# PSUM tag choice for the query-side range computation (maximum and power-of-two scale) in the GNN attention kernel

A Trainium2 kernel in Tile, reviewed for correctness before it was run.

## The reference

~~~python
import numpy as np
import jax
import jax.numpy as jnp
def _softmax(x, axis=-1):
    return jax.nn.softmax(x, axis=axis)
def _gelu(x):
    return jax.nn.gelu(x, approximate=True)
def _silu(x):
    return jax.nn.silu(x)
def _sigmoid(x):
    return jax.nn.sigmoid(x)
def _layernorm(x, axis=-1, eps=1e-05):
    m = jnp.mean(x, axis=axis, keepdims=True)
    v = jnp.var(x, axis=axis, keepdims=True)
    return (x - m) / jnp.sqrt(v + eps)
def _scatter_add(tgt, idx, src, axis=0):
    return tgt.at[idx].add(src)
def _segment_sum(src, seg, n):
    return jax.ops.segment_sum(src, seg, n)
kernel_name = 'mk_gnn_preln_d1_gnn_r8_733625'
def setup_inputs(seed: int=0):
    np.random.seed(seed)
    _w = jnp.asarray
    def _rec_inputs():
        import jax
        import jax.numpy as jnp
        _gk = jax.random.key(seed)
        x = -0.0005963 + 1.001 * jax.random.normal(jax.random.fold_in(_gk, 1), (384, 1024), jnp.float32)
        _s = jax.random.randint(jax.random.fold_in(_gk, 2), (3072,), 0, 384, jnp.int32)
        _d = jax.random.randint(jax.random.fold_in(_gk, 3), (3072,), 0, 384, jnp.int32)
        _loop = jnp.arange(384, dtype=jnp.int32)
        src = jnp.concatenate([_s, _d, _loop])
        dst = jnp.concatenate([_d, _s, _loop])
        _o = jnp.argsort(dst, stable=True)
        src = src[_o]
        dst = dst[_o]
        edge_type_5 = jax.random.randint(jax.random.fold_in(_gk, 12), (6528,), 0, 5, jnp.int32)
        return (x, src, dst, edge_type_5)
    x, src, dst, edge_type_5 = _rec_inputs()
    def _L0_gnn_setup():
        import jax, jax.numpy as jnp
        import numpy as np
        N = 384
        E = 12288
        IN_F = 1024
        OUT_F = 1024
        H = 16
        D = OUT_F // H
        NUM_ETYPES = 4
        def _build_mask(edge_index, edge_type, edge_type_weights, dtype):
            src, dst = (edge_index[0], edge_index[1])
            w = jax.nn.softplus(edge_type_weights)
            mask = jnp.full((N, N), -jnp.inf, dtype=dtype)
            mask = mask.at[src, dst].set(w[edge_type - 1])
            diag = jnp.diagonal(mask)
            idx = jnp.arange(N)
            mask = mask.at[idx, idx].set(jnp.where(jnp.isneginf(diag), w[3], diag))
            return mask
        key = jax.random.key(seed)
        ks = jax.random.split(key, 20)
        p = lambda k, shape: jax.random.normal(k, shape, dtype=jnp.float32) * 0.02
        return {'x': jax.random.normal(ks[0], (N, IN_F), dtype=jnp.float32), 'edge_index': jax.random.randint(ks[1], (2, E), 0, N), 'edge_type': jax.random.randint(ks[2], (E,), 1, NUM_ETYPES + 1), 'edge_type_weights': jnp.ones((NUM_ETYPES,), jnp.float32) + 0.1 * jax.random.normal(ks[3], (NUM_ETYPES,), dtype=jnp.float32), 'wq': p(ks[4], (OUT_F, IN_F)), 'bq': p(ks[5], (OUT_F,)), 'wk': p(ks[6], (OUT_F, IN_F)), 'bk': p(ks[7], (OUT_F,)), 'wv': p(ks[8], (OUT_F, IN_F)), 'bv': p(ks[9], (OUT_F,)), 'wiq': p(ks[10], (OUT_F, OUT_F)), 'biq': p(ks[11], (OUT_F,)), 'wik': p(ks[12], (OUT_F, OUT_F)), 'bik': p(ks[13], (OUT_F,)), 'wiv': p(ks[14], (OUT_F, OUT_F)), 'biv': p(ks[15], (OUT_F,)), 'wo': p(ks[16], (OUT_F, OUT_F)), 'bo': p(ks[17], (OUT_F,))}
    _L0_gnn_all = _L0_gnn_setup()
    _L0_gnn_in = {k: v for k, v in _L0_gnn_all.items() if k in ('edge_type_weights', 'wq', 'bq', 'wk', 'bk', 'wv', 'bv', 'wiq', 'biq', 'wik', 'bik', 'wiv', 'biv', 'wo', 'bo')}
    del _L0_gnn_all
    return {'x': x, 'src': src, 'dst': dst, 'edge_type_5': edge_type_5, 'L0_gnn_edge_type_weights': _L0_gnn_in['edge_type_weights'], 'L0_gnn_wq': _L0_gnn_in['wq'], 'L0_gnn_bq': _L0_gnn_in['bq'], 'L0_gnn_wk': _L0_gnn_in['wk'], 'L0_gnn_bk': _L0_gnn_in['bk'], 'L0_gnn_wv': _L0_gnn_in['wv'], 'L0_gnn_bv': _L0_gnn_in['bv'], 'L0_gnn_wiq': _L0_gnn_in['wiq'], 'L0_gnn_biq': _L0_gnn_in['biq'], 'L0_gnn_wik': _L0_gnn_in['wik'], 'L0_gnn_bik': _L0_gnn_in['bik'], 'L0_gnn_wiv': _L0_gnn_in['wiv'], 'L0_gnn_biv': _L0_gnn_in['biv'], 'L0_gnn_wo': _L0_gnn_in['wo'], 'L0_gnn_bo': _L0_gnn_in['bo']}
def reference(x, src, dst, edge_type_5, L0_gnn_edge_type_weights, L0_gnn_wq, L0_gnn_bq, L0_gnn_wk, L0_gnn_bk, L0_gnn_wv, L0_gnn_bv, L0_gnn_wiq, L0_gnn_biq, L0_gnn_wik, L0_gnn_bik, L0_gnn_wiv, L0_gnn_biv, L0_gnn_wo, L0_gnn_bo):
    import jax
    import jax.numpy as jnp
    def _L0_gnn_ref(x, edge_index, edge_type, edge_type_weights, wq, bq, wk, bk, wv, bv, wiq, biq, wik, bik, wiv, biv, wo, bo):
        import jax, jax.numpy as jnp
        import numpy as np
        N = 384
        E = 12288
        IN_F = 1024
        OUT_F = 1024
        H = 16
        D = OUT_F // H
        NUM_ETYPES = 4
        def _build_mask(edge_index, edge_type, edge_type_weights, dtype):
            src, dst = (edge_index[0], edge_index[1])
            w = jax.nn.softplus(edge_type_weights)
            mask = jnp.full((N, N), -jnp.inf, dtype=dtype)
            mask = mask.at[src, dst].set(w[edge_type - 1])
            diag = jnp.diagonal(mask)
            idx = jnp.arange(N)
            mask = mask.at[idx, idx].set(jnp.where(jnp.isneginf(diag), w[3], diag))
            return mask
        q = x @ wq.T + bq
        k = x @ wk.T + bk
        v = x @ wv.T + bv
        q2 = (q @ wiq.T + biq).reshape(N, H, D).transpose(1, 0, 2)
        k2 = (k @ wik.T + bik).reshape(N, H, D).transpose(1, 0, 2)
        v2 = (v @ wiv.T + biv).reshape(N, H, D).transpose(1, 0, 2)
        mask = _build_mask(edge_index, edge_type, edge_type_weights, x.dtype)
        scale = 1.0 / np.sqrt(D).astype(np.float32)
        scores = jnp.einsum('hnd,hmd->hnm', q2, k2) * scale + mask[None]
        attn = jax.nn.softmax(scores, axis=-1)
        out = jnp.einsum('hnm,hmd->hnd', attn, v2)
        out = out.transpose(1, 0, 2).reshape(N, OUT_F)
        return out @ wo.T + bo
    edge_index = jnp.stack([src, dst])
    h = jnp.maximum(_layernorm(x, axis=-1), 0.0)
    x = x + _L0_gnn_ref(h, edge_index, edge_type_5, L0_gnn_edge_type_weights, L0_gnn_wq, L0_gnn_bq, L0_gnn_wk, L0_gnn_bk, L0_gnn_wv, L0_gnn_bv, L0_gnn_wiq, L0_gnn_biq, L0_gnn_wik, L0_gnn_bik, L0_gnn_wiv, L0_gnn_biv, L0_gnn_wo, L0_gnn_bo)
    return x
_drawn_inputs = setup_inputs
def setup_inputs(seed=0):
    import zlib
    import numpy as np
    out = dict(_drawn_inputs(seed))
    spreads = {}
    factors = {'L0_gnn_edge_type_weights': 61.398,
     'L0_gnn_wq': 8.0,
     'L0_gnn_bq': 8.0,
     'L0_gnn_wk': 8.0,
     'L0_gnn_bk': 64.0,
     'L0_gnn_bv': 7.187,
     'L0_gnn_wiq': 8.0,
     'L0_gnn_biq': 35.58,
     'L0_gnn_wik': 8.0,
     'L0_gnn_bik': 64.0,
     'L0_gnn_biv': 4.526,
     'L0_gnn_bo': 2.887}
    for name, (base, spread) in spreads.items():
        noise = np.random.default_rng([zlib.crc32(name.encode()), seed]).standard_normal(out[name].shape)
        drawn = base * np.exp(spread * noise) if base else spread * noise
        out[name] = jnp.asarray(drawn.astype(out[name].dtype))
    for name, factor in factors.items():
        out[name] = (out[name] * factor).astype(out[name].dtype)
    return out
~~~

## The kernel before

This version deadlocked:

~~~text
DeadlockException: Deadlock detected!
Tile s_1479 (needed by I-1480, InstMatmult from kernel.py::504) is waiting for a slot of tag 's' (without tag= or offset=, a tile's tag is its name) of pool 'psum' (bufs=4); all of that tag's slots are held by s_1084, s_1085, s_1086, s_1087.
If the tiles on a line above must be live at the same time, raise bufs= for their tag or give some of them another tag.
  line 856, in kernel: with tile.TileContext(nc) as tc:
~~~

~~~python
from contextlib import ExitStack
import concourse.bass as bass
import concourse.tile as tile
from concourse import mybir
from concourse.masks import make_identity
from concourse._compat import with_exitstack
F32 = mybir.dt.float32
F32R = mybir.dt.float32r
I32 = mybir.dt.int32
F16 = mybir.dt.float16
PSC = 32768.0
LN_PSC = 10.397207708399179
BF16 = mybir.dt.bfloat16
AF = mybir.ActivationFunctionType
OP = mybir.AluOpType
AX = mybir.AxisListType
N, D, NT, KT, NP = 384, 1024, 3, 8, 8
E = 6528
EC = E // 128
CELLS = N * N
EPS = 1e-5
@with_exitstack
def gnn_kernel(ctx: ExitStack, tc: tile.TileContext, x, edges, erows, etw, wq, wk, wv, wiq, wik, wiv, wo,
               bcol, bo, out):
    nc = tc.nc
    const = ctx.enter_context(tc.tile_pool(name="const", bufs=1))
    big = ctx.enter_context(tc.tile_pool(name="big", bufs=1))
    wpool = ctx.enter_context(tc.tile_pool(name="wpool", bufs=4))
    work = ctx.enter_context(tc.tile_pool(name="work", bufs=2))
    psum = ctx.enter_context(tc.tile_pool(name="psum", bufs=2, space=bass.MemoryType.PSUM))
    dram = ctx.enter_context(tc.tile_pool(name="dram", bufs=1, space=bass.MemoryType.DRAM))
    ctx.enter_context(tc.manual_schedule())
    ACT, DVE, POOL, SP = nc.scalar, nc.vector, nc.gpsimd, nc.sync
    EB = 6
    NTAB, RNG = 3, EC // 3
    JI = [0, 1, 3, 5, 8, 11, 14, RNG]
    WARM = (20, 6, 0)
    PRE, RATE, RATE2, AVLAG = 11.3, 2.72, 2.72, 6
    ON_POOL = {(j, 1) for j in range(24)}
    SUMS = {w: 1 for w in range(5, 16)}
    SUMS.update({w: 1 + w % 2 for w in range(16, 24)})
    SUMS.update({w: 1 for w in range(24, 32)})
    SUMS[24] = 2
    DETECTS = (0, 3, 6, 2, 2, 2, 4, 4, 4, 2, 2, 2, 2, 2, 2, 2)
    def bank(tag):
        return psum.tile([128, 512], F32, tag=tag, name=tag, bufs={"g": 3, "a": 1, "s": 4}[tag])
    def gtile(tag):
        return big.tile([128, 2, KT, N], F32R, tag=tag, name=tag)
    chunks = [("v", m) for m in range(8)] + [("q", m) for m in range(8)]
    chunks += [("iv", k) for k in range(8)] + [("k", m) for m in range(8)]
    for p in range(8):
        chunks += [("iq", p), ("ik", p)]
    chunks += [("o", k) for k in range(8)]
    W = {"v": wv, "q": wq, "k": wk, "iq": wiq, "ik": wik, "iv": wiv, "o": wo}
    raw, whl = {}, {}
    NCH = len(chunks)
    def load(w):
        if w >= NCH:
            return
        n, m = chunks[w]
        raw[w] = wpool.tile([128, D], F32, tag="raw", name="raw", bufs=4)
        nc.sync.dma_start(raw[w], W[n][m])
    def scaled(w):
        return w > 33 or w == 32
    def weight_scale(w):
        n = chunks[w][0]
        if n in ("iq", "ik"):
            return u_g[n[1]] if scaled(w) else None
        return {"iv": u_iv, "o": u_o}.get(n)
    def planes_of(w):
        if chunks[w][0] not in ("iv", "o"):
            whl[w] = [wpool.tile([128, D], F32R, tag="whl", name="whl", bufs=8) for _ in range(2)]
        else:
            t = wpool.tile([128, 2, D], F16, tag="whl", name="whl", bufs=8)
            whl[w] = [t[:, 0, :], t[:, 1, :]]
    def split_hi(w, dve=False):
        if w >= NCH:
            return
        planes_of(w)
        sc = weight_scale(w)
        hi = whl[w][0]
        if sc is not None:
            if dve:
                nc.vector.tensor_scalar(hi, raw[w], sc, None, op0=OP.mult)
            else:
                nc.scalar.activation(hi, raw[w], AF.Copy, scale=sc)
        elif dve:
            nc.vector.tensor_copy(hi, raw[w])
        else:
            nc.scalar.activation(hi, raw[w], AF.Copy)
    def split_lo(w, eng=None):
        if w < NCH:
            hi, lo = whl[w]
            sc = weight_scale(w)
            if sc is not None:
                hi = hi.bitcast(F32) if chunks[w][0] in ("iq", "ik") else hi
                nc.vector.scalar_tensor_tensor(lo, raw[w], sc, hi, op0=OP.mult, op1=OP.subtract)
            else:
                (eng or nc.vector).tensor_tensor(lo, raw[w], hi.bitcast(F32), OP.subtract)
    scans = [("iv", m, 1) for m in range(8)] + [("iq", m, 2) for m in range(8)] + [("ik", m, 3) for m in range(8)]
    scans += [("o", m, 4) for m in range(8)]
    scan, nscan = [big.tile([128, 3, D], F32, tag="g5", name="scan")], [0, 0]
    def scan_load(n):
        for i in range(nscan[0], min(nscan[0] + n, nscan[1] + 3, 32)):
            SP.dma_start(scan[0][:, i % 3, :], W[scans[i][0]][scans[i][1]])
            nscan[0] = i + 1
    def scan_sum(n):
        for i in range(nscan[1], min(nscan[1] + n, nscan[0])):
            x, (_, m, j) = scan[0][:, i % 3, :], scans[i]
            ACT.activation(x, x, AF.Abs, accum_out=l1[:, j, m:m + 1])
            nscan[1] = i + 1
    def power(t, u, src):
        nc.vector.tensor_reduce(t, src, axis=AX.X, op=OP.max)
        nc.vector.tensor_scalar(t.bitcast(I32), t.bitcast(I32), 0x7F800000, None, op0=OP.bitwise_and)
        nc.vector.tensor_scalar(t, t, 1.0e-30, 2.0 ** -14, op0=OP.max, op1=OP.mult)
        nc.vector.reciprocal(u, t)
    def bound(i, t, u, tag="g"):
        ps = bank(tag)
        nc.tensor.matmul(ps[:, 0:8], ones.to_broadcast([128, 128]), l1h[:, i, 0:8], start=True, stop=True)
        power(t, u, ps[:, 0:8])
    def split(w, lo_eng=None):
        split_hi(w)
        split_lo(w, lo_eng)
    G3 = gtile("g3")
    xall = G3.bitcast(F32).rearrange("p a k n -> p (a k n)")
    xt = [xall[:, t * D:(t + 1) * D] for t in range(NT)]
    xn = [xall[:, (NT + t) * D:(NT + t + 1) * D] for t in range(NT)]
    ert = work.tile([128, N], F32, tag="e", name="er", bufs=EB)
    er = ert[:, :2 * EC].bitcast(I32)
    for t in range(NT):
        nc.sync.dma_start(xt[t], x[t * 128:(t + 1) * 128, :])
    nc.sync.dma_start(er, erows)
    load(0)
    ed = const.tile([128, 3 * EC], I32, name="ed")
    nc.sync.dma_start(ed, edges)
    load(1)
    bc = const.tile([128, 48], F32, name="bc")
    nc.sync.dma_start(bc, bcol)
    ew = const.tile([128, 4], F32, name="ew")
    nc.sync.dma_start(ew, etw.partition_broadcast(128))
    ident = const.tile([128, 128], F32, name="ident")
    make_identity(nc, ident)
    upper = const.tile([128, 128], F32, name="upper")
    small = const.tile([128, 48], F32, name="small")
    epsc, sq, dump = (small[:, c:c + 1] for c in range(3))
    w8, vmax = small[:, 4:16], small[:, 16:24]
    t_v, u_v, t_iv, u_iv, t_v2, u_v2, t_o, u_o, t_sum, u_sum, t_out = (small[:, c:c + 1] for c in range(24, 35))
    ones = small[:, 36:37].bitcast(BF16)[:, 0:1]
    bias_ao = small[:, 40:48]
    l1 = const.tile([128, 5, 9], F32, name="l1")
    l1h = l1.bitcast(BF16).rearrange("p a (c two) -> p a c two", two=2)[:, :, :, 1]
    nc.vector.memset(epsc, EPS / 4)
    nc.scalar.activation(sq, epsc, AF.Sqrt)
    edge = const.tile([128, 4, EC], F32, name="edge")
    key, cnt, val = (edge[:, c, :] for c in range(3))
    idx = edge[:, 3, :].bitcast(I32)
    tmpe = ed.bitcast(F32).rearrange("p (a c) -> p a c", a=3)
    tabs = [dram.tile([CELLS + 128, 1], F32, name=f"tab{g}") for g in range(NTAB)]
    ma = const.tile([128, NT, N], F32, name="ma")
    krow = dram.tile([EC, 128], F32, name="krow")
    zero = work.tile([128, N], F32, tag="e", name="zero", bufs=EB)
    mbt = {}
    def mask_consts():
        nc.gpsimd.memset(upper, 1.0)
        nc.gpsimd.memset(ones, 1.0)
        nc.gpsimd.affine_select(upper, upper, pattern=[[1, 128]], compare_op=OP.is_gt, fill=0.0, base=0,
                                channel_multiplier=-1)
        nc.gpsimd.iota(dump.bitcast(I32), pattern=[[0, 1]], base=CELLS, channel_multiplier=1)
        nc.gpsimd.tensor_copy(w8[:, 8:9], dump.bitcast(I32))
        nc.gpsimd.memset(zero, 0.0)
    def mask_fill():
        nc.gpsimd.memset(ma, -3.0e38)
        for j in range(NT):
            nc.gpsimd.tensor_scalar(ma[:, j, j * 128:(j + 1) * 128], ident, 3.0e38, -3.0e38, op0=OP.mult, op1=OP.add)
    def table_clear(g):
        nc.sync.dma_start(tabs[g][:CELLS, :].rearrange("(j p m) o -> p j (m o)", p=128, m=N),
                          zero[:, None, :].to_broadcast([128, NT, N]))
    def mask_floats():
        nc.gpsimd.tensor_copy(ed.bitcast(F32), ed)
    def mask_keys():
        nc.gpsimd.tensor_scalar(tmpe[:, 0, :], tmpe[:, 0, :], float(N), None, op0=OP.mult)
        nc.gpsimd.tensor_tensor(key, tmpe[:, 0, :], tmpe[:, 1, :], OP.add)
    def softplus_a():
        nc.vector.tensor_scalar(w8[:, 0:4], ew, 0.0, None, op0=OP.max)
        nc.vector.scalar_tensor_tensor(w8[:, 4:8], ew, -1.0, ew, op0=OP.mult, op1=OP.min)
    def softplus_b():
        nc.scalar.activation(w8[:, 4:8], w8[:, 4:8], AF.Exp)
        nc.scalar.activation(w8[:, 4:8], w8[:, 4:8], AF.Ln, bias=1.0)
        nc.scalar.activation(sq, epsc, AF.Exp)
    def softplus_c():
        nc.vector.tensor_tensor(w8[:, 4:8], w8[:, 4:8], w8[:, 0:4], OP.add)
        nc.vector.tensor_scalar(w8[:, 4:8], w8[:, 4:8], 8.0, 1.0e-37, op0=OP.mult, op1=OP.max)
    def mask_values():
        t, ty = tmpe[:, 0, :], tmpe[:, 2, :]
        nc.gpsimd.tensor_scalar(val, ty, 0.0, w8[:, 7:8], op0=OP.is_equal, op1=OP.mult)
        for i in range(4):
            nc.gpsimd.tensor_scalar(t, ty, float(i + 1), w8[:, 4 + i:5 + i], op0=OP.is_equal, op1=OP.mult)
            nc.gpsimd.tensor_tensor(val, val, t, OP.add)
    krt = work.tile([128, N], F32, tag="e", name="kr", bufs=EB)
    kf = ert[:, :2 * EC]
    def key_rows():
        nc.gpsimd.tensor_copy(kf, er)
        nc.gpsimd.tensor_scalar(kf[:, :EC], kf[:, :EC], float(N), None, op0=OP.mult)
        nc.gpsimd.tensor_tensor(krt[:, :EC], kf[:, :EC], kf[:, EC:], OP.add)
        nc.sync.dma_start(krow.rearrange("c j -> (c j)").rearrange("(p e) -> p e", p=128), krt[:, :EC])
    rows = {}
    PA = 6
    sc_order = [r * RNG + j for j in range(RNG) for r in range(NTAB)]
    def parts(g):
        return [(r * RNG + g * PA, min(r * RNG + (g + 1) * PA, (r + 1) * RNG)) for r in range(NTAB)]
    krv = {}
    def key_load(g, s):
        if s == 0:
            t = work.tile([128, 2, NT, N], F32, tag="pt", name="rows")
            krv[g] = t.rearrange("p a k n -> p (a k n)")
        c0, c1 = parts(g)[s]
        dst = krv[g][:, s * PA * 128:(s * PA + c1 - c0) * 128]
        for c in range(c0, c1):
            rows[c] = krv[g][:, (s * PA + c - c0) * 128:(s * PA + c - c0 + 1) * 128]
        nc.sync.dma_start(dst, krow[c0:c1, :].rearrange("c j -> (c j)").partition_broadcast(128))
    def mask_base():
        for j in range(NT):
            d = work.tile([128, N], F32, tag="e", name="d", bufs=EB)
            nc.gpsimd.tensor_tensor(d[:, :128], ident, w8[:, 7:8].to_broadcast([128, 128]), OP.mult)
            blk = ma[:, j, j * 128:(j + 1) * 128]
            nc.gpsimd.tensor_tensor(blk, blk, d[:, :128], OP.add)
    def mask_detect(c):
        junk = work.tile([128, 128], mybir.dt.bfloat16, tag="junk", name="junk", bufs=2)
        nc.vector.scalar_tensor_tensor(junk, rows[c], key[:, c:c + 1], upper,
                                       op0=OP.is_equal, op1=OP.mult, accum_out=cnt[:, c:c + 1])
    def mask_index(j0, j1):
        k, n, i, t0 = (a.rearrange("p (r j) -> p r j", r=NTAB)[:, :, j0:j1] for a in (key, cnt, idx, tmpe[:, 0, :]))
        nc.vector.scalar_tensor_tensor(t0, n, 2.0 * CELLS, k, op0=OP.mult, op1=OP.add)
        nc.vector.tensor_scalar(i, t0, w8[:, 8:9], None, op0=OP.min)
    def mask_scatter(i):
        c = sc_order[i]
        nc.gpsimd.indirect_dma_start(out=tabs[c // RNG],
                                     out_offset=bass.IndirectOffsetOnAxis(ap=idx[:, c:c + 1], axis=0),
                                     in_=val[:, c:c + 1], in_offset=None)
    def mask_load(g):
        assert nsc[0] == EC
        if g % 2 == 0:
            mbt["t"] = work.tile([128, 2, NT, N], F32, tag="pt", name="mbs")
        mbt[g] = mbt["t"][:, g % 2, :, :]
        nc.gpsimd.dma_start(mbt[g], tabs[g][:CELLS, :].rearrange("(j p m) o -> p j (m o)", p=128, m=N))
    def mask_select(g):
        nc.vector.copy_predicated(ma, mbt[g].bitcast(I32), mbt[g])
    hT = gtile("g1")
    lnt = work.tile([128, N], F32, tag="e", name="lnt", bufs=EB)
    var, negm, root, vq, inv, rstd = (lnt[:, c:c + NT] for c in (4, 8, 12, 16, 20, 24))
    var = lnt[:, 1:2 * NT:2]
    rrow = work.tile([128, N], F32, tag="rb", name="rrow", bufs=2)
    def ln_bn(t, h):
        nc.vector.bn_stats(lnt[:, 30 + 12 * t + 6 * h:36 + 12 * t + 6 * h], xt[t][:, h * 512:(h + 1) * 512])
    def ln_mean(t):
        nc.vector.bn_aggr(lnt[:, 2 * t:2 * t + 2],
                          lnt[:, 30 + 12 * t:42 + 12 * t].rearrange("p (a b) -> p a b", a=2))
        if t < 2:
            nc.scalar.mul(negm[:, t:t + 1], lnt[:, 2 * t:2 * t + 1], -1.0)
    def ln_root():
        nc.scalar.activation(root, var, AF.Sqrt, bias=epsc, scale=0.25)
        nc.scalar.activation(vq, var, AF.Identity, bias=epsc, scale=0.25)
    def ln_rstd():
        nc.vector.reciprocal(inv, root)
        nc.vector.tensor_tensor(inv, inv, vq, OP.mult)
        nc.vector.tensor_tensor(root, root, inv, OP.add)
        nc.vector.reciprocal(rstd, root)
    def ln_row():
        ps = bank("s")
        for t in range(NT):
            nc.tensor.transpose(ps[:, t * 128:(t + 1) * 128], rstd[:, t:t + 1].to_broadcast([128, 128]), ident)
        nc.scalar.activation(rrow, ps[:, :N], AF.Copy)
    def ln_sub(t, c0, c1, eng):
        src, dst = xt[t][:, c0:c1], xn[t][:, c0:c1]
        if eng is nc.scalar:
            nc.scalar.activation(dst, src, AF.Identity, bias=negm[:, t:t + 1])
        elif eng is nc.gpsimd:
            nc.gpsimd.tensor_tensor(dst, src, lnt[:, 2 * t:2 * t + 1].to_broadcast([128, c1 - c0]), OP.subtract)
        else:
            nc.vector.tensor_scalar(dst, src, lnt[:, 2 * t:2 * t + 1], None, op0=OP.subtract)
    def ln_transpose(t):
        pss = []
        for half in range(2):
            ps = bank("s" if t < 2 else "ga"[half])
            for j in range(4):
                k = half * 4 + j
                nc.tensor.transpose(ps[:, j * 128:(j + 1) * 128], xn[t][:, k * 128:(k + 1) * 128], ident)
            pss.append(ps)
        return pss
    def ln_hi(t, half, ps, eng=None):
        hi = hT[:, 0, half * 4:half * 4 + 4, t * 128:(t + 1) * 128]
        if eng is None:
            nc.scalar.activation(hi, ps.rearrange("p (k n) -> p k n", k=4), AF.Relu)
        else:
            eng.tensor_scalar(hi, ps.rearrange("p (k n) -> p k n", k=4), 0.0, None, op0=OP.max)
    def ln_lo(t, half, ps):
        hi = hT[:, 0, half * 4:half * 4 + 4, t * 128:(t + 1) * 128]
        lo = hT[:, 1, half * 4:half * 4 + 4, t * 128:(t + 1) * 128]
        nc.vector.scalar_tensor_tensor(lo, ps.rearrange("p (k n) -> p k n", k=4), 0.0, hi.bitcast(F32),
                                       op0=OP.max, op1=OP.subtract)
    def warm(n):
        for i in range(n):
            ps = bank("g")
            nc.tensor.transpose(ps[:, :128], ident, ident)
    mask_consts()
    warm(WARM[0])
    ln_bn(0, 0)
    ln_bn(0, 1)
    ln_mean(0)
    ln_sub(0, 0, 512, nc.scalar)
    ln_sub(0, 512, D, nc.gpsimd)
    p0 = ln_transpose(0)
    warm(WARM[1])
    ln_bn(1, 0)
    ln_bn(1, 1)
    ln_mean(1)
    ln_sub(1, 0, 512, nc.scalar)
    ln_sub(1, 512, D, nc.gpsimd)
    ln_hi(0, 0, p0[0])
    ln_hi(0, 1, p0[1])
    key_rows()
    load(2)
    load(3)
    for s in range(NTAB):
        key_load(0, s)
    ln_bn(2, 0)
    ln_bn(2, 1)
    ln_mean(2)
    ln_sub(2, 0, 512, nc.vector)
    ln_sub(2, 512, D, nc.vector)
    p1 = ln_transpose(1)
    warm(WARM[2])
    ln_hi(1, 0, p1[0])
    ln_hi(1, 1, p1[1])
    p2 = ln_transpose(2)
    planes_of(0)
    for c in (slice(0, 512), slice(512, D)):
        ACT.activation(whl[0][0][:, c], raw[0][:, c], AF.Copy)
    for c in (slice(0, 512), slice(512, D)):
        POOL.tensor_tensor(whl[0][1][:, c], raw[0][:, c], whl[0][0][:, c].bitcast(F32), OP.subtract)
    load(4)
    ln_hi(2, 0, p2[0], nc.vector)
    ln_hi(2, 1, p2[1])
    ln_root()
    ln_lo(0, 0, p0[0])
    ln_lo(1, 0, p1[0])
    ln_lo(2, 0, p2[0])
    ln_lo(0, 1, p0[1])
    ln_lo(1, 1, p1[1])
    ln_lo(2, 1, p2[1])
    ln_rstd()
    softplus_a()
    mask_floats()
    split(1, nc.gpsimd)
    split_hi(2)
    softplus_b()
    mask_keys()
    def mm3(ps, lhi, llo, rhi, rlo, first, last):
        nc.tensor.matmul(ps, lhi, rhi, start=first, stop=False)
        nc.tensor.matmul(ps, lhi, rlo, start=False, stop=False)
        nc.tensor.matmul(ps, llo, rhi, start=False, stop=last)
    def colmm(ps, w, src, k):
        hi, lo = whl[w]
        mm3(ps[:, :N], hi[:, k * 128:(k + 1) * 128], lo[:, k * 128:(k + 1) * 128],
            src[:, 0, k, :], src[:, 1, k, :], k == 0, k == KT - 1)
    def evac(ps, hi, lo, bias):
        nc.scalar.activation(hi, ps[:, :N], AF.Identity, bias=bias)
        nc.vector.scalar_tensor_tensor(lo, ps[:, :N], bias, hi.bitcast(F32), op0=OP.add, op1=OP.subtract)
    def evac_row(ps, hi, lo, bias, then=None):
        f = work.tile([128, N], F32, tag="e", name="f", bufs=EB)
        nc.vector.tensor_tensor(f, ps[:, :N], rrow, OP.mult)
        nc.scalar.activation(hi, f, AF.Identity, bias=bias)
        post.append(lambda: nc.vector.scalar_tensor_tensor(lo, f, bias, hi.bitcast(F32), op0=OP.add, op1=OP.subtract))
        if then:
            post.extend(then)
    def evac_v(ps, m, bias):
        f = work.tile([128, N], F32, tag="e", name="f", bufs=EB)
        nc.vector.tensor_tensor(f, ps[:, :N], rrow, OP.mult)
        nc.scalar.activation(vF[:, m, :], f, AF.Identity, bias=bias)
        nc.scalar.activation(f, vF[:, m, :], AF.Abs, accum_out=l1[:, 0, m:m + 1])
    def v_planes(k):
        if 0 <= k < KT:
            nc.scalar.activation(vT[:, 0, k, :], vF[:, k, :], AF.Copy, scale=u_v)
            post.append(lambda: nc.vector.scalar_tensor_tensor(vT[:, 1, k, :], vF[:, k, :], u_v, vT[:, 0, k, :],
                                                               op0=OP.mult, op1=OP.subtract))
    w = 0
    pend, post = [], []
    def flush(last=False):
        while pend:
            pend.pop(0)()
        while last and post:
            post.pop(0)()
    def slot_head(w):
        if w > 0:
            split_hi(w + 2)
        v_planes(w - 9)
        if w != 1:
            flush()
        scan_sum(SUMS.get(w, 0))
        split_lo(w + 2)
        while post:
            post.pop(0)()
        load(w + 5)
        if w >= 3:
            scan_load(3)
    def bounds(w):
        if w == 8:
            bound(0, t_v, u_v)
        if w == 13:
            bound(1, t_iv, u_iv)
    def proj(src, dst, bidx, extra=None):
        nonlocal w
        for m in range(8):
            slot_head(w)
            ps = bank("g")
            if w == 0:
                al = (0, N)
                for a, b, ks, (n0, n1) in ((0, 0, range(KT), (0, 256)), (0, 0, range(KT), (256, N)),
                                           (1, 0, range(4), al), (0, 1, range(4), al), (1, 0, range(4, KT), al),
                                           (0, 1, range(4, KT), al)):
                    for k in ks:
                        nc.tensor.matmul(ps[:, n0:n1], whl[0][a][:, k * 128:(k + 1) * 128], src[:, b, k, n0:n1],
                                         start=(a == b == k == n0 == 0), stop=(b == 1 and k == KT - 1))
            else:
                for k in range(KT):
                    colmm(ps, w, src, k)
                    if w == 1 and k == 3:
                        ln_row()
                        flush()
                    if k == 6:
                        bounds(w)
                    if w == 26 and k == 3:
                        v2_scale()
                    if w == 25 and k == 3:
                        x_turn("q")
                    if w == 26 and k == 6:
                        g_scale("q")
            if dst is None:
                pend.append(lambda ps=ps, m=m: evac_v(ps, m, bc[:, bidx * 8 + m:bidx * 8 + m + 1]))
            else:
                pend.append(lambda ps=ps, m=m: evac_row(ps, dst[:, 0, m, :], dst[:, 1, m, :],
                                                        bc[:, bidx * 8 + m:bidx * 8 + m + 1],
                                                        [lambda: x_max("k", m, dst)] + [lambda: x_top("k")] * (m == 7)
                                                        if bidx == 1 else None))
            if extra:
                extra(m)
            w += 1
    def extra_v(m):
        detect(m)
    def detect(s):
        if s == 0:
            softplus_c()
            mask_values()
        if s < NTAB:
            table_clear(s)
        if 3 <= s < 6:
            key_load(1, s - 3)
        if 9 <= s < 12:
            key_load(2, s - 9)
        detects(DETECTS[s])
        if s >= 3:
            scatters(2)
    nde = [0]
    def detects(n):
        for i in range(nde[0], min(EC, nde[0] + n)):
            mask_detect(sc_order[i])
            if i + 1 == NTAB * JI[1]:
                mask_index(JI.pop(0), JI[0])
            nde[0] = i + 1
    def extra_q(m):
        if m == 5:
            mask_fill()
        detect(8 + m)
    nsc = [0]
    def scatters(n):
        for _ in range(n):
            if nsc[0] < EC:
                mask_scatter(nsc[0])
                nsc[0] += 1
    g2 = gtile("g2").rearrange("p a k n -> p (a k n)")
    vF = g2.bitcast(F32)[:, 0:KT * N].rearrange("p (k n) -> p k n", k=KT)
    vT = g2.bitcast(F16)[:, 2 * KT * N:].rearrange("p (a k n) -> p a k n", a=2, k=KT)
    proj(hT, None, 2, extra_v)
    qT = gtile("g3")
    proj(hT, qT, 0, extra_q)
    cols = const.tile([128, 64], F32, name="cols")
    ncol = [0]
    def col(n=1):
        c = ncol[0]
        ncol[0] += n
        return cols[:, c:c + n]
    GI = {"q": 2, "k": 3}
    amax, top, t_g, u_g = ({n: col(w) for n in "qk"} for w in (8, 1, 1, 1))
    ba = {n: col(8) for n in "qk"}
    cc, nscale, smx, jk8 = col(), col(), col(), col(8)
    SMALL = 2.0 ** -10
    def x_max(n, k, src):
        DVE.tensor_reduce(amax[n][:, k:k + 1], src[:, 0, k, :].bitcast(F32), axis=AX.X, op=OP.max,
                          apply_absolute_value=True)
    def x_top(n):
        DVE.tensor_reduce(top[n], amax[n], axis=AX.X, op=OP.max)
    def x_turn(n):
        ps = bank("s")
        nc.tensor.transpose(ps[:, :128], top[n].to_broadcast([128, 128]), ident)
        DVE.tensor_reduce(top[n], ps[:, :128], axis=AX.X, op=OP.max)
    def bias_sums():
        for n in "qk":
            b = bc[:, 24:32] if n == "q" else bc[:, 32:40]
            ACT.activation(jk8, b, AF.Abs, accum_out=l1[:, GI[n], 8:9])
    def g_scale(n):
        ps = bank("s")
        nc.tensor.matmul(ps[:, 0:9], ones.to_broadcast([128, 128]), l1h[:, GI[n], :], start=True, stop=True)
        DVE.tensor_reduce(smx, ps[:, 0:8], axis=AX.X, op=OP.max)
        DVE.scalar_tensor_tensor(smx, smx, top[n], ps[:, 8:9], op0=OP.mult, op1=OP.add)
        DVE.tensor_scalar(t_g[n].bitcast(I32), smx.bitcast(I32), 0x7F800000, None, op0=OP.bitwise_and)
        DVE.tensor_scalar(t_g[n], t_g[n], SMALL, 2.0 ** -14, op0=OP.max, op1=OP.mult)
        DVE.reciprocal(u_g[n], t_g[n])
        DVE.tensor_scalar(ba[n], bc[:, 24:32] if n == "q" else bc[:, 32:40], u_g[n], None, op0=OP.mult)
    def common_scale():
        DVE.tensor_tensor(cc, u_g["q"], u_g["k"], OP.mult)
        DVE.reciprocal(nscale, cc)
        DVE.tensor_scalar(nscale, nscale, -0.125, None, op0=OP.mult)
    def mask_scale(j):
        DVE.tensor_scalar(ma[:, j, :], ma[:, j, :], cc, -3.0e38, op0=OP.mult, op1=OP.max)
    vhl = {}
    accs = [bank("ssssag"[i]) for i in range(6)]
    for k in range(8):
        slot_head(w)
        hi, lo = whl[w]
        for t in range(NT):
            for h in range(2):
                mm3(accs[t * 2 + h], vT[:, 0, k, t * 128:(t + 1) * 128], vT[:, 1, k, t * 128:(t + 1) * 128],
                    hi[:, h * 512:(h + 1) * 512], lo[:, h * 512:(h + 1) * 512], k == 0, k == KT - 1)
        bounds(w)
        detects(2)
        scatters(2)
        if k == 0:
            mask_base()
        x_max("q", k, qT)
        w += 1
    def v2_early():
        tv = work.tile([128, 512], F32, tag="tv", name="tv", bufs=1)
        nc.scalar.activation(tv, accs[5], AF.Copy)
        accs[5] = tv
    def v2_max(i):
        nc.vector.tensor_reduce(vmax[:, i:i + 1], accs[i], axis=AX.X, op=OP.max, apply_absolute_value=True)
    def v2_top():
        nc.vector.tensor_tensor(u_sum, u_v, u_iv, OP.mult)
        nc.vector.tensor_tensor(t_sum, t_v, t_iv, OP.mult)
        nc.vector.tensor_scalar(bias_ao, bc[:, 40:48], u_sum, None, op0=OP.mult)
        nc.vector.tensor_reduce(vmax[:, 6:7], bias_ao, axis=AX.X, op=OP.max, apply_absolute_value=True)
        nc.vector.tensor_reduce(t_v2, vmax[:, 0:7], axis=AX.X, op=OP.max)
    def v2_scale():
        ps = bank("g")
        nc.tensor.transpose(ps[:, :128], t_v2.to_broadcast([128, 128]), ident)
        power(t_v2, u_v2, ps[:, :128])
        nc.vector.tensor_scalar(bias_ao, bias_ao, u_v2, 0.5, op0=OP.mult, op1=OP.mult)
        nc.vector.scalar_tensor_tensor(t_out, t_v2, 2.0, t_sum, op0=OP.mult, op1=OP.mult)
    def v2_evac(i):
        t, h = divmod(i, 2)
        hi, lo = (vhl["t"][:, t, h * 8:h * 8 + 8, s, :] for s in range(2))
        a = accs[i].rearrange("p (a b) -> p a b", a=8)
        nc.scalar.activation(hi, a, AF.Copy, scale=u_v2)
        post.append(lambda: nc.vector.scalar_tensor_tensor(lo, a, u_v2, hi, op0=OP.mult, op1=OP.subtract))
    def extra_k(m):
        if m == 0:
            pend.extend((lambda i=i: v2_max(i)) for i in (3, 4))
            pend.append(v2_top)
        if m == 2:
            vhl["t"] = big.tile([128, NT, 2 * NP, 2, 64], F16, tag="g4", name="vhl")
        if 2 <= m < 5:
            pend.extend((lambda i=i: v2_evac(i)) for i in ((5, 0), (1, 2), (3, 4))[m - 2])
        scatters(2)
        if m >= 5:
            mask_load(m - 5)
    v2_early()
    for i in (5, 0, 1, 2):
        v2_max(i)
    kT = gtile("g2")
    x_top("q")
    bias_sums()
    proj(hT, kT, 1, extra_k)
    flush(True)
    g1 = gtile("g1").rearrange("p a k n -> p (a k n)")
    aoT = g1.bitcast(F16)[:, :2 * KT * N].rearrange("p (a k n) -> p a k n", a=2, k=KT)
    res = g1.bitcast(F32)[:, KT * N:].rearrange("p (a n) -> p a n", a=NT)
    xb = [res[:, t, :] for t in range(NT)]
    bob = scan[0][:, 2, :]
    W0, WO, J = w, NCH - 8, 24
    qk2, gps, oacc, ptv = {}, {}, {}, []
    sps, es, sts, pls, avs, sums, rb = {}, {}, {}, {}, {}, {}, {}
    rrd = dram.tile([8, 2 * N], F32, name="rrd")
    TERMS = ((0, 0), (1, 0), (0, 1))
    OT = [(0, 0, 512), (0, 512, D), (1, 0, 512), (1, 512, D), (2, 0, 512), (2, 512, 768), (2, 768, D)]
    tasks = {}
    def task(name, eng, dur, fn, deps=(), lag=0.2):
        tasks[name] = (eng, dur, fn, [d for d in deps if d in tasks], lag)
    def pt_setup():
        for _ in range(2):
            f = work.tile([128, 2 * NT * N], F32, tag="pt", name="pt").bitcast(F16)
            ptv.extend(f[:, j * 6 * N:(j + 1) * 6 * N].rearrange("p (c n) -> p c n", c=6) for j in range(2))
    def chunk_mm(c, k):
        if k == 0:
            gps[c] = bank("g")
        colmm(gps[c], c, qT if chunks[c][0] == "iq" else kT, k)
    def qk_hi(c):
        n, p = chunks[c]
        g = n[1]
        t = qk2[g, p] = work.tile([128, 2, N], F16, tag=g + "2", name=g + "2", bufs=3)
        if scaled(c):
            ACT.activation(t[:, 0, :], gps[c][:, :N], AF.Identity, bias=ba[g][:, p:p + 1])
        else:
            f = fq[c] = work.tile([128, N], F32, tag="f", name="f", bufs=2)
            ACT.activation(f, gps[c][:, :N], AF.Identity, bias=ba[g][:, p:p + 1], scale=u_g[g])
            ACT.activation(t[:, 0, :], f, AF.Copy)
    fq = {}
    def qk_lo(c):
        n, p = chunks[c]
        t = qk2[n[1], p]
        ps = gps.pop(c)
        if scaled(c):
            DVE.scalar_tensor_tensor(t[:, 1, :], ps[:, :N], ba[n[1]][:, p:p + 1], t[:, 0, :],
                                     op0=OP.add, op1=OP.subtract)
        else:
            DVE.tensor_tensor(t[:, 1, :], fq[c], t[:, 0, :], OP.subtract)
    def do_S(j):
        p, t = divmod(j, 3)
        q, k = qk2["q", p], qk2["k", p]
        sps[j] = [bank("s"), bank("s")]
        for i, (a, b) in enumerate(((0, 0), (0, 1), (1, 0))):
            for o in range(2):
                r = slice(o * 64, o * 64 + 64)
                nc.tensor.matmul(sps[j][o][:, :N], q[r, a, t * 128:(t + 1) * 128], k[r, b, :],
                                 start=(i == 0), stop=(i == 2))
    def do_ttr(j, o):
        if o == 0:
            sts[j] = work.tile([128, 2], F32, tag="st", name="st", bufs=5)
            es[j] = {}
            if j % 3 == 0:
                sums[j // 3] = work.tile([128, 12], F32, tag="sm", name="sm", bufs=3)
        es[j][o] = work.tile([128, N], F32, tag="e", name="e", bufs=EB)
        DVE.tensor_tensor_reduce(es[j][o], sps[j][o][:, :N], ma[:, j % 3, :], nscale, 3.0e38, OP.add, OP.min,
                                 sts[j][:, o:o + 1])
        if o == 1:
            DVE.tensor_scalar(sts[j], sts[j], LN_PSC, None, op0=OP.add)
    def do_exp(j, o):
        p, t = divmod(j, 3)
        c = 3 * o + t
        ACT.activation(es[j][o], es[j][o], AF.Exp, bias=sts[j][:, o:o + 1], scale=-1.0, accum_out=sums[p][:, c:c + 1])
    def do_hi(j, o):
        pls[j, o] = work.tile([128, 2, N], F16, tag="pp", name="pp", bufs=PB)
        ACT.activation(pls[j, o][:, 0, :], es[j][o], AF.Copy)
    def do_lo(j, o, eng):
        eng.tensor_tensor(pls[j, o][:, 1, :], es[j][o], pls[j, o][:, 0, :], OP.subtract)
    def do_turn(j, o):
        p, t = divmod(j, 3)
        SP.dma_start_transpose(ptv[(2 * p + o) % 4][:, :, t * 128:(t + 1) * 128],
                               pls.pop((j, o)).rearrange("p a n -> p (a n)"))
    def do_row(p):
        SP.dma_start(rrd[p].rearrange("(c p) -> p c", p=128), sums[p][:, 6:12])
        t = rb[p] = work.tile([128, N], F32, tag="rb", name="rb", bufs=2)
        for o in range(2):
            SP.dma_start(t[o * 64:o * 64 + 64, :], rrd[p, o * N:(o + 1) * N].partition_broadcast(64))
    def do_av(p):
        ps = avs[p] = bank("a")
        for k in range(3):
            for j, (sv, sp) in enumerate(TERMS):
                for o in range(2):
                    h = 2 * p + o
                    nc.tensor.matmul(ps[o * 64:o * 64 + 64, :N], vhl["t"][:, k, h, sv, :], ptv[h % 4][:, 3 * sp + k, :],
                                     start=(k == 0 and j == 0), stop=(k == 2 and j == 2))
    def ao_f(p):
        DVE.scalar_tensor_tensor(rb[p], avs.pop(p)[:, :N], 0.5, rb[p], op0=OP.mult, op1=OP.mult)
    def ao_hi(p):
        ACT.activation(aoT[:, 0, p, :], rb[p], AF.Identity, bias=bias_ao[:, p:p + 1])
    def ao_lo(p):
        DVE.scalar_tensor_tensor(aoT[:, 1, p, :], rb.pop(p), bias_ao[:, p:p + 1], aoT[:, 0, p, :],
                                 op0=OP.add, op1=OP.subtract)
    def omm(a, k):
        t, c0, c1 = OT[a]
        if k == 0:
            oacc[a] = bank("g" if a < 3 else "s")
        hh, ll = (z[:, c0:c1] for z in whl[WO + k])
        mm3(oacc[a][:, :c1 - c0], aoT[:, 0, k, t * 128:(t + 1) * 128], aoT[:, 1, k, t * 128:(t + 1) * 128],
            hh, ll, k == 0, k == KT - 1)
    def finish(a):
        t, c0, c1 = OT[a]
        y = xb[t][:, c0:c1]
        DVE.scalar_tensor_tensor(y, oacc[a][:, :c1 - c0], t_out, y, op0=OP.mult, op1=OP.add)
        SP.dma_start(out[t * 128:(t + 1) * 128, c0:c1], y)
    def residual(i):
        t, h = divmod(i, 2)
        c = slice(h * 512, h * 512 + 512)
        POOL.tensor_tensor(xb[t][:, c], xb[t][:, c], bob[:, c], OP.add)
    def out_bound():
        bound(4, t_o, u_o, "a")
        DVE.tensor_tensor(t_out, t_out, t_o, OP.mult)
    def k_scale():
        g_scale("k")
        common_scale()
    PB = 6
    freed, tiles = {}, []
    for c in range(W0 - 4, NCH):
        tiles += [c] * (1 if c >= WO else 2)
    for c in range(W0, NCH):
        i = tiles.index(c) + (c < WO) - 8
        freed[c] = tiles[i] if i >= 0 else -1
    def planes_tasks(c):
        if c >= W0 + 5:
            task(("load", c), "SP", 0.1, lambda: load(c), [("lo", c - 4), ("load", c - 1)], 3.5)
        if c >= W0 + 2:
            task(("hi", c), "ACT", 0.95 if c < WO else 1.04, lambda: split_hi(c),
                 [("load", c), ("hi", c - 1), ("mm", freed[c], KT - 1)])
            task(("lo", c), "DVE", 1.2, lambda: split_lo(c), [("hi", c)])
    task("sel0", "DVE", 1.27, lambda: mask_select(0))
    task("x_k", "PE", 0.3, lambda: x_turn("k"), (), 0.6)
    task("g_k", "PE", 0.1, k_scale, ["x_k"], 2.4)
    task("g_kd", "DVE", 2.0, lambda: None, ["x_k"])
    task("sel1", "DVE", 1.27, lambda: mask_select(1), ["sel0"])
    task("sel2", "DVE", 1.27, lambda: mask_select(2), ["sel1"])
    for t in range(NT):
        task(("ms", t), "DVE", 0.33, lambda t=t: mask_scale(t), ["sel2", "g_k"])
    task("pt", "SP", 0.0, pt_setup, ["sel2"])
    for t in range(NT):
        task(("xb", t), "SP", 0.1, lambda t=t: SP.dma_start(xb[t], x[t * 128:(t + 1) * 128, :]), (), 3)
    task("bob", "SP", 0.1, lambda: SP.dma_start(bob, bo.partition_broadcast(128)), (), 3)
    for p in range(8):
        for n in ("iq", "ik"):
            c = W0 + 2 * p + (n == "ik")
            planes_tasks(c)
            for k in range(KT):
                task(("mm", c, k), "PE", 0.51, lambda c=c, k=k: chunk_mm(c, k), [("lo", c), ("qlo", c - 3)] if k == 0 else [])
            task(("qhi", c), "ACT", 0.56 if scaled(c) else 0.97, lambda c=c: qk_hi(c),
                 [("mm", c, 7), "g_k" if n == "ik" else "", ("S", 3 * p - 7)])
            task(("qlo", c), "DVE", 0.53, lambda c=c: qk_lo(c), [("qhi", c)])
        for j in range(3 * p, 3 * p + 3):
            t = j % 3
            task(("S", j), "PE", 0.56, lambda j=j: do_S(j),
                 [("qlo", W0 + 2 * p), ("qlo", W0 + 2 * p + 1), ("ttr", j - 2, 0), ("ttr", j - 2, 1)])
            for o in range(2):
                task(("ttr", j, o), "DVE", 0.54 + 0.1 * o, lambda j=j, o=o: do_ttr(j, o),
                     [("S", j), ("lo", j - 3, o), ("ms", j), ("ttr", j, 0) if o else "", ("row", p - 3)])
            for o in range(2):
                task(("exp", j, o), "ACT", 0.6, lambda j=j, o=o: do_exp(j, o), [("ttr", j, 1)])
                task(("ehi", j, o), "ACT", 0.41, lambda j=j, o=o: do_hi(j, o),
                     [("exp", j, o)] + [("turn", j - 3, a) for a in range(2)])
                e = POOL if (j, o) in ON_POOL else DVE
                task(("lo", j, o), "POOL" if e is POOL else "DVE", 1.0 if e is POOL else 0.55,
                     lambda j=j, o=o, e=e: do_lo(j, o, e), [("ehi", j, o)])
                task(("turn", j, o), "SP", 0.7, lambda j=j, o=o: do_turn(j, o), [("lo", j, o), ("av", p - 2), "pt"], 2.0)
        task(("rec", p), "DVE", 0.11, lambda p=p: DVE.reciprocal(sums[p][:, 6:12], sums[p][:, 0:6]),
             [("exp", j, o) for j in range(3 * p, 3 * p + 3) for o in range(2)])
        task(("row", p), "SP", 0.3, lambda p=p: do_row(p), [("rec", p), ("aolo", p - 2)], 6.0)
        if p == 0:
            task("ob", "PE", 0.1, out_bound)
        task(("av", p), "PE", 1.66, lambda p=p: do_av(p),
             [("turn", j, o) for j in range(3 * p, 3 * p + 3) for o in range(2)] + [("aof", p - 1), "ob"])
        task(("aof", p), "DVE", 0.5, lambda p=p: ao_f(p), [("av", p), ("row", p)])
        task(("aohi", p), "ACT", 0.5, lambda p=p: ao_hi(p), [("aof", p)])
        task(("aolo", p), "DVE", 0.53, lambda p=p: ao_lo(p), [("aohi", p)])
    for i in range(6):
        task(("res", i), "POOL", 1.2, lambda i=i: residual(i), [("xb", i // 2), "bob", ("lo", 20, 1)])
    for k in range(8):
        planes_tasks(WO + k)
        for a in range(7):
            task(("o", a, k), "PE", 0.64 if a < 5 else 0.32, lambda a=a, k=k: omm(a, k),
                 [("lo", WO + k), ("aolo", k)] + ([("qlo", WO - 3 + a)] if a < 3 else [("ttr", J - 1 - (a < 5), a % 2)] if k == 0 else []))
            if k == 7:
                task(("fin", a), "DVE", 0.6, lambda a=a: finish(a), [("o", a, 7), ("res", 2 * OT[a][0] + (a > 4) + (a in (1, 3)))], 2.0)
    stream = [("mm", c, k) for c in range(W0, WO) for k in range(KT)]
    stream += [("o", a, k) for k in range(6) for a in range(3)]
    stream += [("o", a, k) for k in range(6) for a in range(3, 7)] + [("o", a, 6) for a in range(7)]
    first = int(PRE / 0.51)
    pe, cr = stream[:first], 0.0
    pe.insert(9, "x_k")
    pe.insert(13, "g_k")
    stream = stream[first:]
    for j in range(J + AVLAG + 1):
        if j < J:
            pe.append(("S", j))
        for half in range(2):
            cr += RATE / 2 if j < J else RATE2 / 2
            while cr > 0 and stream:
                cr -= tasks[stream[0]][1]
                pe.append(stream.pop(0))
            if half == 0 and j == 5:
                pe.append("ob")
            if half == 0 and j >= AVLAG and (j - AVLAG) % 3 == 0 and (j - AVLAG) // 3 < 8:
                pe.append(("av", (j - AVLAG) // 3))
    pe += stream + [("o", a, 7) for a in range(7)]
    at, now = {}, 0.0
    for n in pe:
        at[n] = now
        now += tasks[n][1]
    users = {n: [] for n in tasks}
    for n, t in tasks.items():
        for d in t[3]:
            users[d].append(n)
    due = {}
    def needed(n):
        if n not in due:
            eng, dur, _, _, lag = tasks[n]
            d = min([needed(u) for u in users[n]], default=now) - dur - lag
            due[n] = min(d, at.get(n, d))
        return due[n]
    import sys
    sys.setrecursionlimit(10000)
    end, free, left = {}, dict.fromkeys(("PE", "ACT", "DVE", "POOL", "SP"), 0.0), dict(tasks)
    while left:
        best = None
        for n, (eng, dur, _, deps, lag) in left.items():
            if eng == "PE" and n != pe[0]:
                continue
            if all(d in end for d in deps):
                start = max([free[eng]] + [end[d] for d in deps])
                key = (start, needed(n))
                if best is None or key < best[0]:
                    best = key, n
        (start, _), n = best
        eng, dur, fn, _, lag = left.pop(n)
        free[eng] = start + dur
        end[n] = start + dur + lag
        if eng == "PE":
            pe.pop(0)
        fn()
def kernel(x, src, dst, edge_type_5, L0_gnn_edge_type_weights, L0_gnn_wq, L0_gnn_bq, L0_gnn_wk, L0_gnn_bk,
           L0_gnn_wv, L0_gnn_bv, L0_gnn_wiq, L0_gnn_biq, L0_gnn_wik, L0_gnn_bik, L0_gnn_wiv, L0_gnn_biv,
           L0_gnn_wo, L0_gnn_bo):
    import numpy as np
    import concourse.bacc as bacc
    from concourse.bass_utils import run_bass_kernel_spmd
    def rows(w):
        return np.ascontiguousarray(np.asarray(w).reshape(8, 128, 8, 128).transpose(0, 3, 2, 1)).reshape(8, 128, 1024)
    def cols(w):
        return np.ascontiguousarray(np.asarray(w).T).reshape(8, 128, 1024)
    ins = {
        "x": np.asarray(x),
        "edges": np.ascontiguousarray(np.concatenate(
            [np.asarray(a).reshape(EC, 128).T for a in (src, dst, edge_type_5)], axis=1)),
        "erows": np.ascontiguousarray(np.concatenate([np.asarray(a).reshape(128, EC) for a in (src, dst)], axis=1)),
        "etw": np.asarray(L0_gnn_edge_type_weights),
        "wq": rows(L0_gnn_wq), "wk": rows(L0_gnn_wk), "wv": rows(L0_gnn_wv),
        "wiq": rows(L0_gnn_wiq), "wik": rows(L0_gnn_wik),
        "wiv": cols(L0_gnn_wiv), "wo": cols(L0_gnn_wo),
        "bcol": np.ascontiguousarray(np.concatenate(
            [np.asarray(b).reshape(8, 128).T for b in (L0_gnn_bq, L0_gnn_bk, L0_gnn_bv, L0_gnn_biq, L0_gnn_bik, L0_gnn_biv)],
            axis=1)),
        "bo": np.asarray(L0_gnn_bo),
    }
    nc = bacc.Bacc("TRN2", target_bir_lowering=False, num_devices=1)
    arrays, args = {}, []
    for name, a in ins.items():
        arrays[f"in_{name}_dram"] = a
        args.append(nc.dram_tensor(f"in_{name}_dram", a.shape, mybir.dt.from_np(a.dtype), kind="ExternalInput").ap())
    args.append(nc.dram_tensor("out_0_dram", (N, D), F32, kind="ExternalOutput").ap())
    with tile.TileContext(nc) as tc:
        gnn_kernel(tc, *args)
    r = run_bass_kernel_spmd(nc, [arrays], core_ids=[0])
    return r.results[0]["out_0_dram"]
~~~

## The change

The kernel bounds the inner query and key projections so that they can be held as scaled fp16 high and low planes. Each bound turns a per-partition maximum across partitions on the tensor engine, sums weight magnitudes with a ones matmul, and derives a power-of-two scale. The query bound is computed inside the k projection, while four `s` banks still hold value accumulators, so its two short-lived PSUM tiles now come from tag `g`. The key bound runs later, when the `s` banks are free, and stays there.

~~~diff
--- before.py
+++ after.py
@@ -499,17 +499,17 @@
                           apply_absolute_value=True)
     def x_top(n):
         DVE.tensor_reduce(top[n], amax[n], axis=AX.X, op=OP.max)
     def x_turn(n):
-        ps = bank("s")
+        ps = bank("g" if n == "q" else "s")
         nc.tensor.transpose(ps[:, :128], top[n].to_broadcast([128, 128]), ident)
         DVE.tensor_reduce(top[n], ps[:, :128], axis=AX.X, op=OP.max)
     def bias_sums():
         for n in "qk":
             b = bc[:, 24:32] if n == "q" else bc[:, 32:40]
             ACT.activation(jk8, b, AF.Abs, accum_out=l1[:, GI[n], 8:9])
     def g_scale(n):
-        ps = bank("s")
+        ps = bank("g" if n == "q" else "s")
         nc.tensor.matmul(ps[:, 0:9], ones.to_broadcast([128, 128]), l1h[:, GI[n], :], start=True, stop=True)
         DVE.tensor_reduce(smx, ps[:, 0:8], axis=AX.X, op=OP.max)
         DVE.scalar_tensor_tensor(smx, smx, top[n], ps[:, 8:9], op0=OP.mult, op1=OP.add)
         DVE.tensor_scalar(t_g[n].bitcast(I32), smx.bitcast(I32), 0x7F800000, None, op0=OP.bitwise_and)
~~~

## The check

The check is the build for the chip, then a run in the instruction-level simulator with its race detector on. The run must end, and the outputs must be finite and agree with the reference within bounds. The ways it can end:

A. it passes
B. a data race: two accesses to the same memory (SBUF, PSUM or DRAM) that nothing orders, a PSUM bank conflict among them
C. a semaphore race: a wait that different increments can meet, or an increment or clear that is not ordered with a wait and can change what the wait sees
D. deadlock or hang: instructions wait on each other for ever, whether the build finds the cycle, the simulator stops, or the run times out
E. NaN or inf turns up in an output or on the way
F. wrong values: finite, but they differ from the reference by more than the check allows
G. a read of memory that was never written or still holds another tile's data, or an access out of bounds
H. the build refuses the kernel: no space, an operand or instruction that the hardware rules do not allow, or a check of the builder such as low-precision accumulation
I. the chip stops the program with an error

## The review, before the run

**The reported deadlock.** `x_turn("q")` runs at w=25. The `s` banks hold `accs[0..3]` until `v2_evac`, which needs `u_v2` from `v2_scale` at w=26. That closed the cycle.

With tag `g` (3 banks):
- At w=25 the earlier holders are `accs[5]`, ps24 and ps25.
- `accs[5]` is freed by the ACT copy in `v2_early`. ps24 is freed by the DVE multiply that `slot_head(25)` flushes. Neither waits on later PE work.
- At w=26, ps26, the `v2_scale` tile and the `g_scale("q")` tile need three banks, and ps25 has already been flushed.

This cycle is gone.

**Other slots.**
- PSUM is 3+1+4 = 8 one-bank tiles, which matches the eight banks in the Trainium skill's PSUM page.
- `x_turn("k")` and `g_scale("k")` use `s` after `flush(True)`, when all `accs` are released.
- `S(j)` waits for `ttr(j-2)`, `mm(c,0)` for `qlo(c-3)`, and `av(p)` for `aof(p-1)` and `ob`.
- `e` is covered by `("lo", j-3, o)`, `pp` by `("turn", j-3, a)`, `q2`/`k2` by `("S", 3*p-7)`, `raw` by `("lo", c-4)`, and `sm` by `("row", p-3)`.
- SBUF comes to about 206 KiB per partition, which is tight but inside 208.

**Inputs of the query scale.** `SUMS` totals 11+12+9 = 32 scans, and 25 are done by w=24. The iq and ik rows of `l1` are therefore complete. `bias_sums` fills column 8. `x_top("q")` follows all eight `x_max`. `split_hi(32)` runs at w=30, after `u_g["q"]` is written at w=26. All safe.

**Inputs of the key scale: the least trusted place.** `u_g["k"]` is written only by `g_scale("k")`, inside task `g_k`. It is read by `weight_scale(w)` for every scaled ik chunk, and `scaled(w)` is `w > 33 or w == 32`. Chunk 33 is exempt, but chunk 35 (ik, pair 1) is scaled.

Its task is built with `[("load", c), ("hi", c-1), ("mm", freed[c], KT - 1)]`. For c=35:
- `("load", 35)` is not a task, because load tasks start at 37.
- `tiles.index(35)` is 14, so i = 14+1-8 = 7 and `freed[35]` = 31. `("mm", 31, 7)` is not a task either.
- Both are filtered out, leaving only `("hi", 34)`. Nothing names `g_k`.

The list scheduler emits by earliest start:
- `("hi", 34)` starts at 0 and ends at 0.95+0.2 = 1.15, so `("hi", 35)` starts at 1.15.
- `g_k` sits at index 13 of `pe`, behind twelve 0.51 matmuls and `x_k`, so it starts near 6.42.

`split_hi(35)` is therefore emitted long before the write. Dependencies follow emission order, so the later write is only ordered after this read. No semaphore makes the read wait for the value.

The column belongs to `cols`, a `const` tile. No earlier code writes that column, and no other tile shares its bytes, so the simulator supplies NaN. The chain is `hi = raw * NaN`, then the chunk 35 matmuls, `k2` for pair 1, and the scores of heads 2 and 3. The output projection mixes those heads into every output element.

`split_lo(35)` probably reads the same stale scalar. Chunk 37 is safe, because `freed[37]` = 33 and `mm(33,7)` follows `g_k`. The `o` chunks lack an `ob` dependency, but `mm(44,7)` lies well behind `ob` in the PE order.

The earlier build failed while scheduling, after tracing had finished, so it never exercised this read.

**Numerics otherwise.** The bounds are loose powers of two, and scaled q2 and k2 sit near 1 with fp16 high and low planes. `mask_scale` clamps at -3.0e38, and `nscale` returns masked scores to a finite large value. The exponentials peak at 32768, below the fp16 limit. These look sound.

**Races.** The changed PSUM tiles have one PE writer and DVE readers that Tile orders. The premature scalar read is ordered before the write, so it is not a race. The remaining doubt is whether the simulator names it as NaN or as a read of unwritten memory.

Chances: A 9%, B 4%, C 1%, D 5%, E 48%, F 4%, G 25%, H 3%, I 1%.

Forecast: E.

## The result

The version read memory that it had not written, or went out of bounds.

~~~text
RuntimeError: Attempt to read data for sbuf tensor cols_1083 (id: 139) accessed memory that's uninitialized
~~~

## The repair

A later version passed the same check. Against the failing version:

~~~diff
--- before.py
+++ after.py
@@ -710,7 +710,7 @@
             task(("load", c), "SP", 0.1, lambda: load(c), [("lo", c - 4), ("load", c - 1)], 3.5)
         if c >= W0 + 2:
             task(("hi", c), "ACT", 0.95 if c < WO else 1.04, lambda: split_hi(c),
-                 [("load", c), ("hi", c - 1), ("mm", freed[c], KT - 1)])
+                 [("load", c), ("hi", c - 1), ("mm", freed[c], KT - 1), "g_k"])
             task(("lo", c), "DVE", 1.2, lambda: split_lo(c), [("hi", c)])
     task("sel0", "DVE", 1.27, lambda: mask_select(0))
     task("x_k", "PE", 0.3, lambda: x_turn("k"), (), 0.6)
~~~

## Why

**The fault.** The weight planes of chunk 35 are scaled by a column that has not yet been written when `split_hi(35)` is emitted.

The chunk list holds eight `v`, eight `q`, eight `iv` and eight `k` chunks, so `W0` is 32. Chunk 32 is `("iq", 0)`, 33 is `("ik", 0)`, 34 is `("iq", 1)` and 35 is `("ik", 1)`.

`weight_scale` returns `u_g[n[1]] if scaled(w) else None`, and `scaled` is `w > 33 or w == 32`. Chunk 33 is exempt. Chunk 35 is not, so it reads `u_g["k"]`, a column of the tile `cols`, which is the tensor the message names. Only `DVE.reciprocal(u_g[n], t_g[n])` in `g_scale("k")` writes that column, and only the task `g_k` calls that.

**Why the read comes first.** The task was built with `[("load", c), ("hi", c-1), ("mm", freed[c], KT - 1)]`, and `task` drops every name that is not yet a task.
- For c = 35, load tasks begin at 37, so the first name is dropped.
- `tiles` holds each chunk from 28 to 47 twice, so `tiles.index(35)` is 14, i is 14 + 1 - 8 = 7, and `freed[35]` is 31. Chunk 31 has no `mm` task, so that name is dropped too.
- Only `("hi", 34)` remains, and by the same count that task has no dependency at all.

In the list scheduler `("hi", 34)` starts at 0 and ends at 0.95 + 0.2 = 1.15, so `("hi", 35)` starts at 1.15. On PE, `g_k` sits at index 13 behind twelve groups of 0.51 and `x_k` of 0.3, which puts it at 6.42. The scheduler calls `fn()` in order of start, so the read is emitted before the write. An access order built from that sequence can only hold the later write behind the earlier read. The read finds bytes that nothing wrote.

`split_lo(35)` reads the same scalar. It can start at 2.47 or 3.74, depending on how its tie with `sel1` falls, and both are before 6.42.

**The edit before the run.** The two `bank("g" if n == "q" else "s")` lines play no part in this fault. They removed the slot deadlock that stopped the previous build. That version has the same dependency list, but its build ended before any read could be checked.

**The repair.** It consists of one added name, `"g_k"`, in the dependency list of the `hi` tasks. `g_k` is created before the loop over `p` that calls `planes_tasks`, so the filter keeps it. `("hi", 35)` can now be picked only after `k_scale` has been emitted, and `("lo", 35)` depends on `("hi", 35)`. Both reads then follow the write and are ordered behind it. This is a cure: the scalar holds the real scale, nothing was filled in to quiet the check, and the later version passed.

The name is wider than the fault needs. Chunk 34 uses `u_g["q"]`, which is written at w = 26. Chunk 37 was already safe, because `freed[37]` is 33 and `("mm", 33, 7)` follows `g_k` in PE order. Adding the name only for `ik` chunks should suffice (not run).

**Not settled.** The message names the tensor but no instruction and no column. Whether `split_hi(35)` or `split_lo(35)` tripped it is not shown. By dependency the first is the likelier.

## On a chip

By the code it would do harm on a chip: the planes of chunk 35 would be multiplied by whatever bytes the column happened to hold, while `common_scale` and `mask_scale` use the true scale. Unless those bytes happened to equal the scale, the scores of heads 2 and 3 would then be wrong, and the output projection mixes those heads into every output element. This rests on the code alone; nothing shown says what unwritten SBUF holds on a chip.

## The review in hindsight

The review named the cause, down to the chunk, the filtered dependencies and the times 1.15 and 6.42, but forecast E and gave G 25%. The deciding step was to ask, for the scaled `ik` chunks, which task writes `u_g["k"]` and whether the `hi` task names it.

The letter was lost at "so the simulator supplies NaN". The review then followed that NaN through the matmuls to the output. The question was how the run fails first. The read of a never-written column comes before any product of it can reach an output, and the check lists such a read as a case of its own. The review saw this doubt in its last paragraph and weighed it the wrong way.

One smaller flaw: "`split_lo(35)` probably reads the same stale scalar" could have been settled by counting. Its latest start is 3.74, still before 6.42, and the scalar is unwritten rather than stale.

## What to carry to other kernels

Where a kernel emits its instructions from a hand-built task list, list every scalar and tile that each task reads, and check that the task which writes it is among the dependencies that survive filtering, directly or through another task, or comes before one of them in a fixed order such as the PE order here. Work out the first trips by number, because dependencies on earlier chunks may be silently dropped there while later trips are covered by accident. When an edit clears a build-time deadlock, check the code again for faults that only a run could show. A value consumed before its producer is emitted may be refused at the read itself, before any NaN appears downstream.
